# A change to a kernel

A Trainium2 kernel in raw Bass. Each change is traced through the code before it is run; then its result is given, and at the end why.

## The inputs

From the reference program:

~~~python
kernel_name = 'mk_metaformer_d1_conv_nhwc96_1182cf'
_drawn_inputs = setup_inputs
def setup_inputs(seed: int = 0):
    np.random.seed(seed)
    _w = jnp.asarray
    def _rec_inputs():
        import jax
        import jax.numpy as jnp
        _gk = jax.random.key(seed)
        x = 0.0001108 + 1 * jax.random.normal(jax.random.fold_in(_gk, 1), (32, 112, 112, 96), jnp.float32)
        return x
    x = _rec_inputs()
    def _L0_conv_setup():
        import jax, jax.numpy as jnp
        import numpy as np
        CH = 96
        key = jax.random.key(seed)
        x = jax.random.normal(key, (32, 112, 112, CH), dtype=jnp.float32)
        base = jnp.array([[1.0, 0.0, -1.0], [0.0, 1.0, 0.0], [-1.0, 0.0, 1.0]], dtype=jnp.float32)
        kernel = jnp.tile(base[:, :, None, None], (1, 1, 1, CH))
        return {'x': x, 'kernel': kernel}
    _L0_conv_all = _L0_conv_setup()
    _L0_conv_in = {k: v for k, v in _L0_conv_all.items() if k in ('kernel', )}
    del _L0_conv_all
    def _L0_ffn_setup():
        import jax, jax.numpy as jnp
        import numpy as np
        def _float_quantize(x, exp_bits, man_bits):
            bias = 2 ** (exp_bits - 1) - 1
            _, e = jnp.frexp(x)
            e = e - 1
            e = jnp.maximum(e, 1 - bias)
            scale = jnp.exp2((e - man_bits).astype(x.dtype))
            q = jnp.round(x / scale) * scale
            max_val = jnp.asarray((2.0 - 2.0 ** (-man_bits)) * 2.0 ** bias, x.dtype)
            q = jnp.where(jnp.abs(q) > max_val, jnp.sign(q) * jnp.inf, q)
            return jnp.where(x == 0, jnp.zeros_like(x), q)
        EXP_MUL, MAN_MUL = (5, 2)
        EXP_ACC, MAN_ACC = (5, 10)
        q_mul = lambda x: _float_quantize(x, EXP_MUL, MAN_MUL)
        q_acc = lambda x: _float_quantize(x, EXP_ACC, MAN_ACC)
        def _qlinear(x, W, b):
            y = q_acc(jnp.einsum('bsk,nk->bsn', q_mul(x), q_mul(W)))
            return q_acc(y + q_mul(b))
        key = jax.random.key(seed)
        ks = jax.random.split(key, 5)
        n_embd, hidden = (96, 4 * 96)
        B, S = (16, 4096)
        s_in = 1.0 / np.sqrt(n_embd)
        s_h = 1.0 / np.sqrt(hidden)
        return {'x': jax.random.normal(ks[0], (B, S, n_embd), jnp.float32), 'W1': jax.random.normal(ks[1], (hidden, n_embd), jnp.float32) * s_in, 'b1': jax.random.normal(ks[2], (hidden,), jnp.float32) * s_in, 'W2': jax.random.normal(ks[3], (n_embd, hidden), jnp.float32) * s_h, 'b2': jax.random.normal(ks[4], (n_embd,), jnp.float32) * s_h}
    _L0_ffn_all = _L0_ffn_setup()
    _L0_ffn_in = {k: v for k, v in _L0_ffn_all.items() if k in ('W1', 'b1', 'W2', 'b2', )}
    del _L0_ffn_all
    return {
        "x": x,
        "L0_conv_kernel": _L0_conv_in["kernel"],
        "L0_ffn_W1": _L0_ffn_in["W1"],
        "L0_ffn_b1": _L0_ffn_in["b1"],
        "L0_ffn_W2": _L0_ffn_in["W2"],
        "L0_ffn_b2": _L0_ffn_in["b2"],
    }
def setup_inputs(seed=0):
    import zlib
    import numpy as np
    out = dict(_drawn_inputs(seed))
    spreads = {}
    factors = {'L0_ffn_b2': 4.08}
    for name, (base, spread) in spreads.items():
        noise = np.random.default_rng([zlib.crc32(name.encode()), seed]).standard_normal(out[name].shape)
        drawn = base * np.exp(spread * noise) if base else spread * noise
        out[name] = jnp.asarray(drawn.astype(out[name].dtype))
    for name, factor in factors.items():
        out[name] = (out[name] * factor).astype(out[name].dtype)
    return out
~~~

## The kernel

This version passes the check below.

~~~python
from contextlib import ExitStack
import concourse.bass as bass
from concourse import mybir
F32 = mybir.dt.float32
F16 = mybir.dt.float16
BF16 = mybir.dt.bfloat16
F8 = mybir.dt.float8e5
I16 = mybir.dt.int16
U16 = mybir.dt.uint16
ALU = mybir.AluOpType
ACT = mybir.ActivationFunctionType
DY = 3
DX = 3
PAIR = 2
CG = 1
TAPS = PAIR * DX
IMGS = 2
CW = 8
HALF = CW // 2
BAND_RING = 3
NORM_RING = 2
FFN_RING = 7
ACT_COLS = 5
EPS_C = 1e-6
EPS_T = 1e-5
ROUND8 = 2.0 ** 31
def metaformer(nc, x, conv_kernel, w1, b1, w2, b2, bands, out):
    B, H, W, C = x.shape
    HID = w1.shape[0]
    P = 128
    J = HID // P
    CHUNKS = W // CW
    UNIT = IMGS * CHUNKS
    GROUPS = C // PAIR
    NB = C * DX
    TOK = CW * H
    assert W % CW == 0 and C % PAIR == 0 and HID % P == 0 and HALF * H <= 512 and PAIR * IMGS * W <= 512
    assert B % IMGS == 0 and 2 * GROUPS % BAND_RING == 0
    assert 2 * UNIT % NORM_RING == 0 and 2 * UNIT % FFN_RING == 0
    with ExitStack() as ctx:
        def sb(name, shape, dt):
            return ctx.enter_context(nc.sbuf_tensor(name, shape, dt))
        def ps(name, shape, dt=F32):
            return ctx.enter_context(nc.psum_tensor(name, shape, dt))
        def sem(name):
            return ctx.enter_context(nc.semaphore(name))
        images = sb("images", [H, 2, IMGS, C, W], F32)
        xf = sb("xf", [P, FFN_RING, CW, C], F32)
        xn = sb("xn", [H, NORM_RING, CW, C], F32)
        band_ring = sb("band_ring", [H, BAND_RING, TAPS, H], F32)
        hid = sb("hid", [P, 2, J * TOK + P - H], F16)
        xt = sb("xt", [P, 2, TOK // 2], U16)
        xq = sb("xq", [H, 2, HALF, P], BF16)
        y = sb("y", [H, 2, CW, C], F16)
        w1t = sb("w1t", [C, HID], F16)
        w2t = sb("w2t", [P, J, C], F16)
        b1q = sb("b1q", [P, J], F32)
        b2q = sb("b2q", [H, C], F16)
        ident = sb("ident", [P, P], BF16)
        stats = sb("stats", [H, 2, 2, CW, 3], F32)
        std = sb("std", [H, 2, 2, CW], F32)
        rstd = sb("rstd", [H, 2, CW], F32)
        neg_mean = sb("neg_mean", [H, 2, CW], F32)
        eps = sb("eps", [H, 2], F32)
        conv_ps = ps("conv_ps", [P, 2, 512])
        hid_ps = ps("hid_ps", [P, 2, 2, 512])
        xt_ps = ps("xt_ps", [P, 1024], BF16)
        y_ps = ps("y_ps", [P, 512])
        rstd_t = xt_ps[0:H, 512:512 + 2 * CW].bitcast(F32)
        xq_8 = xq[:, :, :, :].bitcast(F8).rearrange("p b v (c o) -> p b v c o", o=2)
        xt_8 = xt[:, :, :].bitcast(F8).rearrange("p b (v h o) -> p b v o h", v=HALF, o=2)
        STAGED_FROM = UNIT
        QUARTERS = 4
        QGROUPS = GROUPS // QUARTERS
        QB = NB // QUARTERS
        band_stage = images[:, 1, :, :, :].rearrange("p i c w -> p (i c w)")[:, 0:2 * QB * H] \
            .rearrange("p (s g n h) -> p s g n h", s=2, g=QGROUPS, h=H)
        xf_flat = xf[:, :, :, :].rearrange("p r w c -> p (r w c)")
        free = [0]
        def staged(parts, n):
            a = xf_flat[0:parts, free[0]:free[0] + n]
            free[0] += n
            assert free[0] <= FFN_RING * CW * C
            return a
        ones = staged(H, 2 * H)
        PARTS = 3
        part_rows = [slice(32 * k, 32 * k + DY) for k in range(PARTS)]
        KP = 32 * (PARTS - 1) + DY
        shift = staged(KP, H).bitcast(BF16)
        is_centre = staged(KP, 1)
        taps_in = staged(KP, NB)
        taps = staged(KP, NB)
        part = staged(KP, NB).bitcast(BF16)[:, 0:NB]
        taps_16 = staged(KP, NB).bitcast(BF16)[:, 0:NB]
        w1f = staged(P, J * C).rearrange("p (j c) -> p j c", j=J)
        w2f = staged(C, HID)
        w_16 = staged(P, HID).bitcast(BF16)[:, 0:HID]
        w_8 = staged(P, HID).bitcast(F8)[:, 0:HID]
        b1_in = staged(P, J)
        b1_8 = staged(P, J).bitcast(F8)[:, 0:J]
        b2_in = staged(H, C)
        b2_8 = staged(H, C).bitcast(F8)[:, 0:C]
        SETUP_COLS = 4
        SETUPS = H // SETUP_COLS
        STEP_SETUPS = 5
        band_ps = [bank[0:H, 0:SETUP_COLS * QB] for bank in (conv_ps[:, 0], conv_ps[:, 1], y_ps)]
        w1_in, w2_in, small_in, taps_sem = sem("w1_in"), sem("w2_in"), sem("small_in"), sem("taps_in")
        consts = sem("consts")
        prep = sem("prep")
        w_mm, w_copied = sem("w_mm"), sem("w_copied")
        band_mm = sem("band_mm")
        band_col = [sem("band_col_dve"), sem("band_col_act")]
        bands_out = [sem(f"bands_out{i}") for i in range(QUARTERS)]
        xn_in = [sem(f"xn_in{i}") for i in range(NORM_RING)]
        xf_in = [sem(f"xf_in{i}") for i in range(FFN_RING)]
        x_out = [sem(f"x_out{i}") for i in range(FFN_RING)]
        band_in = [sem(f"band_in{i}") for i in range(BAND_RING)]
        conv_mm, conv_saved, with_conv = sem("conv_mm"), sem("conv_saved"), sem("with_conv")
        stats_done, std_done, rstd_done, neg_done = sem("stats_done"), sem("std_done"), sem("rstd_done"), sem("neg_done")
        normed = [sem("normed_act"), sem("normed_dve")]
        xq_done, xt_mm, xt_copied = sem("xq_done"), sem("xt_mm"), sem("xt_copied")
        hid_mm, hid_cast, hid_biased, hid_quant = sem("hid_mm"), sem("hid_cast"), sem("hid_biased"), sem("hid_quant")
        y_mm, y_cast, y_biased, summed = sem("y_mm"), sem("y_cast"), sem("y_biased"), sem("summed")
        LOOP = 2 * UNIT
        FFN_AT = UNIT
        CONV_AT = -2
        NORM_AT = -UNIT - 2
        LOOP_AT = FFN_AT + 4
        TOTAL = B * CHUNKS
        LAST = max(0, (TOTAL + NORM_AT - 2 - LOOP_AT) // LOOP)
        END = FFN_AT + TOTAL + 4
        def ffn_in(t):
            return 0 <= t - FFN_AT < TOTAL
        def norm_in(t):
            return 0 <= t - NORM_AT < TOTAL
        def conv_channels(t):
            m, k = divmod(t - CONV_AT, UNIT)
            return range(C * k // UNIT, C * (k + 1) // UNIT) if 0 <= m < B // IMGS else range(0)
        def saved_in(t, lo, hi):
            return [ch // PAIR for ch in conv_channels(t)[lo:hi] if ch % PAIR == PAIR - 1]
        def wait(eng, s, n):
            if not (isinstance(n, int) and n <= 0):
                eng.wait_ge(s, n)
        def chunk_at(e):
            k = e % CHUNKS
            return (e // UNIT) % 2, e // CHUNKS % IMGS, slice(CW * k, CW * k + CW)
        def dma_count(r, e, ring, per=LOOP):
            return (per // ring) * 16 * r + 16 * (e // ring + 1)
        def setups(c, t):
            n = STEP_SETUPS * (t - NORM_AT)
            return range(n, min(n + STEP_SETUPS, QUARTERS * SETUPS)) if c == t and n >= 0 else range(0)
        def run(eng, step):
            for c in range(NORM_AT - 1, LOOP_AT):
                step(0, c, c)
            if LAST:
                with eng.Fori(0, LAST) as r:
                    for c in range(LOOP_AT, LOOP_AT + LOOP):
                        step(r, c, c)
            for c in range(LOOP_AT, END - LOOP * LAST):
                step(LAST, c, LOOP * LAST + c)
        with nc.Block() as block:
            @block.gpsimd
            def _(pool):
                for i, v in enumerate((EPS_T, EPS_C)):
                    op = pool.memset(eps[:, i:i + 1], v)
                op.then_inc(consts, 1)
                pool.memset(ones, 1.0).then_inc(consts, 1)
                pool.memset(ident[:, :], 1.0).then_inc(consts, 1)
                pool.memset(shift, 0.0).then_inc(consts, 1)
                pool.memset(taps_16, 0.0).then_inc(consts, 1)
                pool.wait_ge(consts, 5)
                for k, rows in enumerate(part_rows):
                    if k:
                        pool.wait_ge(consts, 5 + 2 * k)
                    pool.affine_select(out=shift[rows, :], in_=ones[rows, :], pattern=[[1, 2 * H]],
                                       compare_op=ALU.is_equal, fill=0.0, base=-(H - 2),
                                       channel_multiplier=-1).then_inc(consts, 1)
                    pool.affine_select(out=is_centre[rows, :], in_=ones[rows, 0:1], pattern=[[1, 1]],
                                       compare_op=ALU.is_equal, fill=0.0, base=1,
                                       channel_multiplier=-1).then_inc(consts, 1)
                pool.wait_ge(consts, 11)
                pool.affine_select(out=ident[:, :], in_=ident[:, :], pattern=[[1, P]], compare_op=ALU.is_equal,
                                   fill=0.0, base=0, channel_multiplier=-1).then_inc(consts, 1)
                pool.memset(xq[:, :, :, C:P], 0.0).then_inc(consts, 1)
                pool.memset(hid[:, :, J * TOK:], 0.0).then_inc(consts, 1)
                def add_conv(r, c):
                    e = c + 2 - FFN_AT
                    b, i, cols = chunk_at(e)
                    if e % UNIT == 0:
                        wait(pool, conv_saved, GROUPS * (2 * r + e // UNIT + 1))
                    pool.wait_ge(xf_in[e % FFN_RING], dma_count(r, e, FFN_RING))
                    x2 = xf[0:H, e % FFN_RING]
                    pool.tensor_tensor(x2, x2, images[:, b, i, :, cols].rearrange("p c w -> p w c"),
                                       ALU.add).then_inc(with_conv, 1)
                def add_ffn(r, c, t):
                    e = c - 3 - FFN_AT
                    if norm_in(t - 1):
                        wait(pool, normed[1], LOOP * r + c - NORM_AT)
                    wait(pool, y_biased, LOOP * r + e + 1)
                    res = xf[0:H, e % FFN_RING]
                    pool.tensor_tensor(res, res, y[:, e % 2], ALU.add).then_inc(summed, CW)
                def step(r, c, t):
                    if ffn_in(t - 3):
                        add_ffn(r, c, t)
                    if ffn_in(t + 2):
                        add_conv(r, c)
                run(pool, step)
            @block.sync
            def _(sp):
                for rows in part_rows:
                    sp.dma_start(taps_in[rows, :].rearrange("p (d c) -> p d c", d=DX),
                                 conv_kernel.rearrange("y x i c -> y x (i c)")).then_inc(taps_sem, 16)
                sp.dma_start(w1f, w1.rearrange("(j p) c -> p j c", p=P)).then_inc(w1_in, 16)
                with nc.allow_non_contiguous_dma(reason="384 biases, once"):
                    sp.dma_start(b1_in[:, :], b1.rearrange("(j p) -> p j", p=P)).then_inc(small_in, 16)
                sp.dma_start(b2_in, b2.rearrange("(a c) -> a c", a=1).broadcast_to([H, C])).then_inc(small_in, 16)
                sp.dma_start(w2f, w2).then_inc(w2_in, 16)
                def chunk_of(dram, r, e):
                    n, cols = e // CHUNKS, chunk_at(e)[2]
                    if isinstance(r, int):
                        return dram[2 * IMGS * r + n, :, cols, :]
                    return dram[bass.ds(2 * IMGS * r + n, 1), :, cols, :].rearrange("b h w c -> (b h) w c")
                def step(r, c, t):
                    if norm_in(t + 1):
                        e = c + 1 - NORM_AT
                        for s in normed:
                            wait(sp, s, LOOP * r + e - NORM_RING + 1)
                        sp.dma_start(xn[:, e % NORM_RING], chunk_of(x, r, e)).then_inc(xn_in[e % NORM_RING], 16)
                    if ffn_in(t + 3):
                        e = c + 3 - FFN_AT
                        wait(sp, x_out[e % FFN_RING], dma_count(r, e - FFN_RING, FFN_RING))
                    if ffn_in(t - 3):
                        e = c - 3 - FFN_AT
                        wait(sp, summed, CW * (LOOP * r + e + 1))
                        sp.dma_start(chunk_of(out, r, e), xf[0:H, e % FFN_RING]).then_inc(x_out[e % FFN_RING], 16)
                    if ffn_in(t + 3):
                        e = c + 3 - FFN_AT
                        sp.dma_start(xf[0:H, e % FFN_RING], chunk_of(x, r, e)).then_inc(xf_in[e % FFN_RING], 16)
                    for ch in conv_channels(t + 1):
                        if ch % PAIR == 0:
                            n = GROUPS * ((c + 1 - CONV_AT) // UNIT) + ch // PAIR
                            wait(sp, conv_mm, 2 * GROUPS * r + n - BAND_RING + 1)
                            sp.dma_start(band_ring[:, n % BAND_RING], bands[ch // PAIR]) \
                                .then_inc(band_in[n % BAND_RING], 16)
                done = {(SETUPS * (q + 1) - 1) // STEP_SETUPS + NORM_AT: q for q in range(QUARTERS)}
                for c in range(NORM_AT - 1, LOOP_AT):
                    if c == CONV_AT - 1:
                        for s in bands_out:
                            sp.wait_ge(s, 16)
                    step(0, c, c)
                    if c in done:
                        q = done[c]
                        for s in band_col:
                            sp.wait_ge(s, SETUPS // 2 * (q + 1))
                        sp.dma_start(bands[QGROUPS * q:QGROUPS * (q + 1)].rearrange("g h n k -> h g n k"),
                                     band_stage[:, q % 2]).then_inc(bands_out[q], 16)
                if LAST:
                    with sp.Fori(0, LAST) as r:
                        for c in range(LOOP_AT, LOOP_AT + LOOP):
                            step(r, c, c)
                for c in range(LOOP_AT, END - LOOP * LAST):
                    step(LAST, c, LOOP * LAST + c)
                for i in range(FFN_RING):
                    sp.wait_ge(x_out[i], dma_count(0, TOTAL - 1 - (TOTAL - 1 - i) % FFN_RING, FFN_RING))
            @block.tensor
            def _(pe):
                pe.wait_ge(consts, 14)
                pe.wait_ge(prep, 2)
                for j in range(J):
                    mm = pe.matmul(hid_ps[0:C, 0, 0, P * j:P * j + P], w_16[:, C * j:C * j + C], ident[:, :],
                                   start=True, stop=True)
                mm.then_inc(w_mm, 1)
                pe.wait_ge(prep, 4)
                for j in range(J):
                    mm = pe.matmul(hid_ps[:, 1, 0, C * j:C * j + C], w_16[0:C, P * j:P * j + P], ident[0:C, 0:C],
                                   start=True, stop=True)
                mm.then_inc(w_mm, 1)
                pe.wait_ge(prep, 31)
                pe.wait_ge(w_copied, 2)
                def build(n):
                    q, i = divmod(n, SETUPS)
                    if n >= 3:
                        pe.wait_ge(band_col[(n - 3) % 2], (n - 3) // 2 + 1)
                    for a in range(SETUP_COLS):
                        h = SETUP_COLS * i + a
                        mm = pe.matmul(band_ps[n % 3][:, QB * a:QB * (a + 1)], shift[:, H - 1 - h:2 * H - 1 - h],
                                       taps_16[:, QB * q:QB * (q + 1)], start=True, stop=True)
                    mm.then_inc(band_mm, 1)
                def to_channels(r, c):
                    e = c - FFN_AT
                    wait(pe, xq_done, LOOP * r + e + 1)
                    wait(pe, xt_copied, LOOP * r + e)
                    for v in range(HALF):
                        mm = pe.matmul(xt_ps[:, H * v:H * v + H], xq[:, c % 2, v, :], ident[0:H, 0:H],
                                       start=True, stop=True, is_transpose=True)
                    mm.then_inc(xt_mm, 1)
                def ffn1_free(r, c, j):
                    if j == 0:
                        wait(pe, xt_copied, LOOP * r + c - FFN_AT + 1)
                    wait(pe, hid_cast, J * (LOOP * r + c - FFN_AT) + max(0, j - 1))
                def ffn1(r, c, j):
                    k = (J * (c - FFN_AT) + j) % 2
                    for u in range(2):
                        mm = pe.matmul(hid_ps[:, k, u, 0:HALF * H], w1t[:, P * j:P * j + P],
                                       xt_8[0:C, c % 2, HALF // 2 * u:HALF // 2 * (u + 1)], start=True, stop=True)
                    mm.then_inc(hid_mm, 1)
                def ffn2(r, c, u):
                    n = 2 * (LOOP * r + c - FFN_AT) + u
                    if u == 0:
                        wait(pe, hid_quant, LOOP * r + c - FFN_AT + 1)
                    wait(pe, y_cast, n)
                    for w in range(HALF):
                        tok = (HALF * u + w) * H
                        for j in range(J):
                            mm = pe.matmul(y_ps[:, C * w:C * w + C], hid[:, c % 2, TOK * j + tok:TOK * j + tok + P],
                                           w2t[:, j, :], start=(j == 0), stop=(j == J - 1))
                    mm.then_inc(y_mm, 1)
                def conv(r, c, t, ch, next_waits):
                    m = (c - CONV_AT) // UNIT
                    g, i = divmod(ch, PAIR)
                    n = GROUPS * m + g
                    if i == 0:
                        if g == 0:
                            if t == CONV_AT:
                                for s in band_col:
                                    pe.wait_ge(s, QUARTERS * SETUPS // 2)
                            for s in normed:
                                wait(pe, s, LOOP * r + UNIT * (m + 1))
                        wait(pe, conv_saved, 2 * GROUPS * r + n - 1)
                        pe.wait_ge(band_in[n % BAND_RING], dma_count(r, n, BAND_RING, 2 * GROUPS))
                    dst = conv_ps[0:H, n % 2, IMGS * W * i:IMGS * W * (i + 1)].rearrange("p (m w) -> p m w", m=IMGS)
                    for dx in (1, 0, 2):
                        if dx == 2 and next_waits:
                            next_waits()
                        lo, hi = max(0, 1 - dx), min(W, W + 1 - dx)
                        mm = pe.matmul(dst[:, :, lo:hi], band_ring[:, n % BAND_RING, PAIR * dx + i, :],
                                       images[:, m % 2, :, ch, lo + dx - 1:hi + dx - 1], start=(dx == 1),
                                       stop=(dx == 2), skip_group_check=True)
                    if i == PAIR - 1:
                        mm.then_inc(conv_mm, 1)
                def convs(r, c, t, lo, hi, next_waits=None):
                    chans = conv_channels(t)[lo:hi]
                    for ch in chans:
                        conv(r, c, t, ch, next_waits if ch == chans[-1] else None)
                    if next_waits and not len(chans):
                        next_waits()
                def step(r, c, t):
                    now, before = ffn_in(t), ffn_in(t - 1)
                    for n in setups(c, t):
                        build(n)
                    if now:
                        to_channels(r, c)
                    convs(r, c, t, 0, 1, (lambda: ffn1_free(r, c, 0)) if now else None)
                    if now:
                        ffn1(r, c, 0)
                        ffn1(r, c, 1)
                    convs(r, c, t, 1, 3, (lambda: ffn1_free(r, c, 2)) if now else None)
                    if now:
                        ffn1(r, c, 2)
                    if before:
                        ffn2(r, c - 1, 0)
                    convs(r, c, t, 3, C)
                    if before:
                        ffn2(r, c - 1, 1)
                run(pe, step)
            @block.scalar
            def _(act):
                act.wait_ge(w_mm, 1)
                nc.scalar.activation(w1t[:, :], hid_ps[0:C, 0, 0, 0:HID], ACT.Identity).then_inc(w_copied, 1)
                act.wait_ge(w_mm, 2)
                nc.scalar.activation(w2t[:, :, :], hid_ps[:, 1, 0, 0:J * C].rearrange("p (j c) -> p j c", j=J),
                                     ACT.Identity).then_inc(w_copied, 1)
                def build(n):
                    q, i = divmod(n, SETUPS)
                    act.wait_ge(band_mm, n + 1)
                    if q >= 2 and i == 1:
                        act.wait_ge(bands_out[q - 2], 16)
                    nc.scalar.activation(band_stage[:, q % 2, :, :, SETUP_COLS * i:SETUP_COLS * (i + 1)],
                                         band_ps[n % 3].rearrange("p (h g n) -> p g n h", h=SETUP_COLS, n=TAPS),
                                         ACT.Identity).then_inc(band_col[1], 1)
                def copy_xt(r, c):
                    e = c - FFN_AT
                    wait(act, xt_mm, LOOP * r + e + 1)
                    nc.scalar.activation(xt[:, c % 2], xt_ps[:, 0:TOK // 2].bitcast(U16),
                                         ACT.Identity).then_inc(xt_copied, 1)
                def cast_hid(r, c, j):
                    k = (J * (c - FFN_AT) + j) % 2
                    wait(act, hid_mm, J * (LOOP * r + c - FFN_AT) + j + 1)
                    if j == 0:
                        wait(act, y_mm, 2 * (LOOP * r + c - FFN_AT) - 2)
                    nc.scalar.activation(hid[:, c % 2, TOK * j:TOK * (j + 1)].rearrange("p (u n) -> p u n", u=2),
                                         hid_ps[:, k, :, 0:HALF * H], ACT.Identity).then_inc(hid_cast, 1)
                def cast_y(r, c, u):
                    n = 2 * (LOOP * r + c - FFN_AT) + u
                    wait(act, y_mm, n + 1)
                    if u == 0:
                        wait(act, summed, CW * (LOOP * r + c - FFN_AT - 1))
                    nc.scalar.activation(y[:, c % 2, HALF * u:HALF * u + HALF, :],
                                         y_ps[0:H, 0:HALF * C].rearrange("p (w c) -> p w c", c=C),
                                         ACT.Identity).then_inc(y_cast, 1)
                def normalise(r, c):
                    e = c - NORM_AT
                    b, i, cols = chunk_at(e)
                    wait(act, neg_done, LOOP * r + e + 1)
                    wait(act, with_conv, LOOP * r + e - LOOP + 1)
                    if e == STAGED_FROM:
                        for s in bands_out:
                            act.wait_ge(s, 16)
                    for w in range(ACT_COLS):
                        op = nc.scalar.activation(images[:, b, i, :, cols.start + w], xn[:, e % NORM_RING, w, :],
                                                  ACT.Identity, bias=neg_mean[:, c % 2, w:w + 1],
                                                  scale=rstd[:, c % 2, w:w + 1])
                    op.then_inc(normed[0], 1)
                def save_conv(r, c, t, lo, hi):
                    m = (c - CONV_AT) // UNIT
                    for g in saved_in(t, lo, hi):
                        n = GROUPS * m + g
                        wait(act, conv_mm, 2 * GROUPS * r + n + 1)
                        nc.scalar.activation(
                            images[:, m % 2, :, PAIR * g:PAIR * (g + 1), :].rearrange("p i c w -> p c i w"),
                            conv_ps[0:H, n % 2, 0:PAIR * IMGS * W].rearrange("p (c i w) -> p c i w", c=PAIR,
                                                                             i=IMGS),
                            ACT.Identity).then_inc(conv_saved, 1)
                def deviation(r, c, t):
                    wait(act, stats_done, LOOP * r + c - NORM_AT + 1)
                    for i, there in enumerate((ffn_in(t + 1), norm_in(t))):
                        if there:
                            op = nc.scalar.activation(std[:, c % 2, i, :], stats[:, c % 2, i, :, 2], ACT.Sqrt,
                                                      bias=eps[:, i:i + 1], scale=1.0 / C)
                    op.then_inc(std_done, 1)
                def step(r, c, t):
                    now, before, norm = ffn_in(t), ffn_in(t - 1), norm_in(t)
                    for n in setups(c, t):
                        if n % 2:
                            build(n)
                    if ffn_in(t + 1) or norm:
                        deviation(r, c, t)
                    if now:
                        copy_xt(r, c)
                    save_conv(r, c - 1, t - 1, 3, C)
                    if now:
                        cast_hid(r, c, 0)
                    save_conv(r, c, t, 0, 1)
                    if now:
                        cast_hid(r, c, 1)
                    save_conv(r, c, t, 1, 3)
                    if before:
                        cast_y(r, c - 1, 0)
                    if now:
                        cast_hid(r, c, 2)
                    if norm:
                        normalise(r, c)
                    if before:
                        cast_y(r, c - 1, 1)
                run(act, step)
            @block.vector
            def _(dve):
                dve.wait_ge(w1_in, 16)
                dve.tensor_copy(w_8[:, 0:J * C], w1f.rearrange("p j c -> p (j c)"),
                                saturate=False).then_inc(prep, 1)
                dve.wait_ge(prep, 1)
                dve.tensor_copy(w_16[:, 0:J * C], w_8[:, 0:J * C]).then_inc(prep, 1)
                dve.wait_ge(w_mm, 1)
                dve.wait_ge(w2_in, 16)
                dve.tensor_copy(w_8[0:C, :], w2f, saturate=False).then_inc(prep, 1)
                dve.wait_ge(prep, 3)
                dve.tensor_copy(w_16[0:C, :], w_8[0:C, :]).then_inc(prep, 1)
                dve.wait_ge(taps_sem, 16 * PARTS)
                dve.wait_ge(consts, 14)
                for rows in part_rows:
                    tv = taps[rows, :].rearrange("p (g d i) -> p d g i", d=DX, i=PAIR)
                    ti = taps_in[rows, :].rearrange("p (d g i) -> p d g i", d=DX, i=PAIR)
                    lo = GROUPS // 2
                    for d in range(DX):
                        for half in range(2):
                            gs = slice(lo * half, lo * (half + 1))
                            if d == 1:
                                op = dve.tensor_scalar(tv[:, d, gs], ti[:, d, gs], is_centre[rows, :], None, ALU.add)
                            else:
                                op = dve.tensor_copy(tv[:, d, gs], ti[:, d, gs])
                            op.then_inc(prep, 1)
                steps = 4 + 2 * DX * PARTS
                for k in range(PARTS):
                    dve.wait_ge(prep, steps)
                    for rows in part_rows[k:]:
                        dst = taps_16 if rows is part_rows[k] else part
                        dve.tensor_copy(dst[rows, :], taps[rows, :]).then_inc(prep, 1)
                        steps += 1
                    dve.wait_ge(prep, steps)
                    for rows in part_rows[k + 1:]:
                        dve.tensor_tensor(taps[rows, :], taps[rows, :], part[rows, :], ALU.subtract).then_inc(prep, 1)
                        steps += 1
                dve.wait_ge(small_in, 32)
                dve.tensor_copy(b1_8[:, :], b1_in[:, :], saturate=False).then_inc(prep, 1)
                dve.tensor_copy(b2_8, b2_in, saturate=False).then_inc(prep, 1)
                dve.wait_ge(prep, 33)
                dve.tensor_copy(b1q[:, :], b1_8[:, :]).then_inc(prep, 1)
                dve.tensor_copy(b2q[:, :], b2_8).then_inc(prep, 1)
                def build(n):
                    q, i = divmod(n, SETUPS)
                    dve.wait_ge(band_mm, n + 1)
                    if q >= 2 and i == 0:
                        dve.wait_ge(bands_out[q - 2], 16)
                    dve.tensor_copy(band_stage[:, q % 2, :, :, SETUP_COLS * i:SETUP_COLS * (i + 1)],
                                    band_ps[n % 3].rearrange("p (h g n) -> p g n h", h=SETUP_COLS, n=TAPS)) \
                        .then_inc(band_col[0], 1)
                def add_bias(r, c, j):
                    n = J * (LOOP * r + c - FFN_AT) + j
                    wait(dve, hid_cast, n + 1)
                    part_j = hid[:, c % 2, TOK * j:TOK * (j + 1)]
                    dve.tensor_scalar(part_j, part_j, b1q[:, j:j + 1], None, ALU.add).then_inc(hid_biased, 1)
                def quantise(r, c):
                    n = LOOP * r + c - FFN_AT
                    wait(dve, hid_biased, J * n + J)
                    bits = hid[:, c % 2, 0:J * TOK]
                    dve.tensor_scalar(bits.bitcast(U16), bits.bitcast(I16), ROUND8, -ROUND8, ALU.add,
                                      ALU.add).then_inc(hid_quant, 1)
                def moments(i, c, src):
                    for w in range(0, CW, 2):
                        op = dve.bn_stats(stats[:, c % 2, i, w:w + 2, :].rearrange("p w s -> p (w s)"),
                                          src[:, w:w + 2, :].rearrange("p w c -> p c w"))
                    return op
                def statistics(r, c, t):
                    if norm_in(t):
                        e = c - NORM_AT
                        wait(dve, normed[0], LOOP * r + e - 1)
                        wait(dve, normed[1], LOOP * r + e - 1)
                        dve.wait_ge(xn_in[e % NORM_RING], dma_count(r, e, NORM_RING))
                        op = moments(1, c, xn[:, e % NORM_RING])
                    if ffn_in(t + 1):
                        e = c + 1 - FFN_AT
                        wait(dve, with_conv, LOOP * r + e + 1)
                        wait(dve, xq_done, LOOP * r + e - 1)
                        op = moments(0, c, xf[0:H, e % FFN_RING])
                    op.then_inc(stats_done, 1)
                def add_y_bias(r, c):
                    wait(dve, y_cast, 2 * (LOOP * r + c - FFN_AT) + 2)
                    dve.tensor_tensor(y[:, c % 2], y[:, c % 2], b2q[:, :].unsqueeze(1).broadcast_to([H, CW, C]),
                                      ALU.add).then_inc(y_biased, 1)
                def invert(r, c, t):
                    k = LOOP * r + c - NORM_AT
                    if ffn_in(t + 1):
                        wait(dve, xt_copied, LOOP * r + c - FFN_AT + 1 if ffn_in(t) else 0)
                    wait(dve, std_done, k + 1)
                    if ffn_in(t + 1):
                        op = dve.reciprocal(rstd_t, std[:, c % 2, 0])
                    if norm_in(t):
                        op = dve.reciprocal(rstd[:, c % 2], std[:, c % 2, 1])
                    op.then_inc(rstd_done, 1)
                    dve.wait_ge(rstd_done, k + 1)
                    if norm_in(t):
                        dve.scalar_tensor_tensor(out=neg_mean[:, c % 2, :], in0=stats[:, c % 2, 1, :, 1], scalar=-1.0,
                                                 in1=rstd[:, c % 2], op0=ALU.mult, op1=ALU.mult) \
                            .then_inc(neg_done, 1)
                def scale(r, c):
                    e = c - FFN_AT
                    for w in range(CW):
                        op = dve.scalar_tensor_tensor(
                            out=xq_8[:, c % 2, w // 2, 0:C, w % 2], in0=xf[0:H, e % FFN_RING, w, :],
                            scalar=stats[:, (c - 1) % 2, 0, w, 1:2], in1=rstd_t[:, w:w + 1].broadcast_to([H, C]),
                            op0=ALU.subtract, op1=ALU.mult, saturate=False)
                    op.then_inc(xq_done, 1)
                def normalise(r, c):
                    e = c - NORM_AT
                    b, i, cols = chunk_at(e)
                    wait(dve, with_conv, LOOP * r + e - LOOP + 1)
                    if e == STAGED_FROM:
                        for s in bands_out:
                            dve.wait_ge(s, 16)
                    for w in range(ACT_COLS, CW):
                        op = dve.tensor_scalar(images[:, b, i, :, cols.start + w], xn[:, e % NORM_RING, w, :],
                                               stats[:, c % 2, 1, w, 1:2], rstd[:, c % 2, w:w + 1],
                                               ALU.subtract, ALU.mult)
                    op.then_inc(normed[1], 1)
                def step(r, c, t):
                    now, before, after, norm = ffn_in(t), ffn_in(t - 1), ffn_in(t + 1), norm_in(t)
                    if after or norm:
                        statistics(r, c, t)
                    for n in setups(c, t):
                        if n % 2 == 0:
                            build(n)
                    if now:
                        scale(r, c)
                    if before:
                        for j in range(J):
                            add_bias(r, c - 1, j)
                        quantise(r, c - 1)
                    if after or norm:
                        invert(r, c, t)
                    if ffn_in(t - 2):
                        add_y_bias(r, c - 2)
                    if norm:
                        normalise(r, c)
                run(dve, step)
_INS = ["x", "L0_conv_kernel", "L0_ffn_W1", "L0_ffn_b1", "L0_ffn_W2", "L0_ffn_b2"]
def kernel(**inputs):
    import numpy as np
    import concourse.bacc as bacc
    from concourse.bass_utils import run_bass_kernel_spmd
    nc = bacc.Bacc("TRN2", target_bir_lowering=False, num_devices=1,
                   dynamic_dma_scratch_size=1024)
    arrays, args = {}, []
    for name in _INS:
        a = np.ascontiguousarray(inputs[name])
        arrays[f"in_{name}"] = a
        args.append(nc.dram_tensor(f"in_{name}", a.shape, mybir.dt.from_np(a.dtype), kind="ExternalInput").ap())
    H, C = inputs["x"].shape[1], inputs["x"].shape[3]
    bands = nc.dram_tensor("bands", (C // CG // 2, H, TAPS * CG, H), F32, kind="Internal").ap()
    out = nc.dram_tensor("out", inputs["x"].shape, F32, kind="ExternalOutput").ap()
    metaformer(nc, *args, bands, out)
    r = run_bass_kernel_spmd(nc, [arrays], core_ids=[0])
    return r.results[0]["out"]
~~~

## The check

Each version is built for the chip and then run in the instruction-level simulator with its race detector on. The run must end, and the outputs must be finite and agree with the reference within bounds. A version can fail by a data race, a semaphore race, a deadlock, NaN or inf, wrong values, a read of memory that it has not written, or a refusal by the build. The simulator fills memory that was never written with NaN and refuses most reads of bytes that still belong to an earlier tile. The race detector takes semaphore waits and drains, with what follows from them, as order. Queue order serves between TensorE's matmuls and transposes, except in the row-tile case below; on another engine it does not order a compute instruction's write after an earlier compute instruction's read, whatever the distance. It also counts as data races, when nothing orders them, two engines on one PSUM bank and 32-partition quadrant, reads included; two matmuls from different row tiles of one tiling mode into one bank and quadrant; and two Pool instructions in which different Q7 cores both read or both write the same 16 partitions, the cores being counted from each operand's start partition. A wait on an engine's compute instruction covers its earlier compute instructions. Most reads of SBUF or PSUM bytes last written under another tensor's name are refused, padding included.

## Change 1, to the kernel above

~~~diff
--- before.py
+++ after.py
@@ -21,6 +21,7 @@
 NORM_RING = 2
 FFN_RING = 7
 ACT_COLS = 5
+ACT_FIRST = 2
 EPS_C = 1e-6
 EPS_T = 1e-5
 ROUND8 = 2.0 ** 31
@@ -117,6 +118,7 @@
         band_in = [sem(f"band_in{i}") for i in range(BAND_RING)]
         conv_mm, conv_saved, with_conv = sem("conv_mm"), sem("conv_saved"), sem("with_conv")
         stats_done, std_done, rstd_done, neg_done = sem("stats_done"), sem("std_done"), sem("rstd_done"), sem("neg_done")
+        rstd_t_done = sem("rstd_t_done")
         normed = [sem("normed_act"), sem("normed_dve")]
         xq_done, xt_mm, xt_copied = sem("xq_done"), sem("xt_mm"), sem("xt_copied")
         hid_mm, hid_cast, hid_biased, hid_quant = sem("hid_mm"), sem("hid_cast"), sem("hid_biased"), sem("hid_quant")
@@ -398,19 +400,21 @@
                     nc.scalar.activation(y[:, c % 2, HALF * u:HALF * u + HALF, :],
                                          y_ps[0:H, 0:HALF * C].rearrange("p (w c) -> p w c", c=C),
                                          ACT.Identity).then_inc(y_cast, 1)
-                def normalise(r, c):
+                def normalise(r, c, lo, hi):
                     e = c - NORM_AT
                     b, i, cols = chunk_at(e)
-                    wait(act, neg_done, LOOP * r + e + 1)
-                    wait(act, with_conv, LOOP * r + e - LOOP + 1)
-                    if e == STAGED_FROM:
-                        for s in bands_out:
-                            act.wait_ge(s, 16)
-                    for w in range(ACT_COLS):
+                    if lo == 0:
+                        wait(act, neg_done, LOOP * r + e + 1)
+                        wait(act, with_conv, LOOP * r + e - LOOP + 1)
+                        if e == STAGED_FROM:
+                            for s in bands_out:
+                                act.wait_ge(s, 16)
+                    for w in range(lo, hi):
                         op = nc.scalar.activation(images[:, b, i, :, cols.start + w], xn[:, e % NORM_RING, w, :],
                                                   ACT.Identity, bias=neg_mean[:, c % 2, w:w + 1],
                                                   scale=rstd[:, c % 2, w:w + 1])
-                    op.then_inc(normed[0], 1)
+                    if hi == ACT_COLS:
+                        op.then_inc(normed[0], 1)
                 def save_conv(r, c, t, lo, hi):
                     m = (c - CONV_AT) // UNIT
                     for g in saved_in(t, lo, hi):
@@ -438,18 +442,20 @@
                     if now:
                         copy_xt(r, c)
                     save_conv(r, c - 1, t - 1, 3, C)
+                    if norm:
+                        normalise(r, c, 0, ACT_FIRST)
                     if now:
                         cast_hid(r, c, 0)
                     save_conv(r, c, t, 0, 1)
                     if now:
                         cast_hid(r, c, 1)
                     save_conv(r, c, t, 1, 3)
+                    if now:
+                        cast_hid(r, c, 2)
                     if before:
                         cast_y(r, c - 1, 0)
-                    if now:
-                        cast_hid(r, c, 2)
                     if norm:
-                        normalise(r, c)
+                        normalise(r, c, ACT_FIRST, ACT_COLS)
                     if before:
                         cast_y(r, c - 1, 1)
                 run(act, step)
@@ -537,21 +543,17 @@
                     wait(dve, y_cast, 2 * (LOOP * r + c - FFN_AT) + 2)
                     dve.tensor_tensor(y[:, c % 2], y[:, c % 2], b2q[:, :].unsqueeze(1).broadcast_to([H, CW, C]),
                                       ALU.add).then_inc(y_biased, 1)
-                def invert(r, c, t):
+                def invert_c(r, c):
                     k = LOOP * r + c - NORM_AT
-                    if ffn_in(t + 1):
-                        wait(dve, xt_copied, LOOP * r + c - FFN_AT + 1 if ffn_in(t) else 0)
                     wait(dve, std_done, k + 1)
-                    if ffn_in(t + 1):
-                        op = dve.reciprocal(rstd_t, std[:, c % 2, 0])
-                    if norm_in(t):
-                        op = dve.reciprocal(rstd[:, c % 2], std[:, c % 2, 1])
-                    op.then_inc(rstd_done, 1)
+                    dve.reciprocal(rstd[:, c % 2], std[:, c % 2, 1]).then_inc(rstd_done, 1)
                     dve.wait_ge(rstd_done, k + 1)
-                    if norm_in(t):
-                        dve.scalar_tensor_tensor(out=neg_mean[:, c % 2, :], in0=stats[:, c % 2, 1, :, 1], scalar=-1.0,
-                                                 in1=rstd[:, c % 2], op0=ALU.mult, op1=ALU.mult) \
-                            .then_inc(neg_done, 1)
+                    dve.scalar_tensor_tensor(out=neg_mean[:, c % 2, :], in0=stats[:, c % 2, 1, :, 1], scalar=-1.0,
+                                             in1=rstd[:, c % 2], op0=ALU.mult, op1=ALU.mult).then_inc(neg_done, 1)
+                def invert_t(r, c, t):
+                    wait(dve, xt_copied, LOOP * r + c - FFN_AT + 1 if ffn_in(t) else 0)
+                    wait(dve, std_done, LOOP * r + c - NORM_AT + 1)
+                    dve.reciprocal(rstd_t, std[:, c % 2, 0]).then_inc(rstd_t_done, 1)
                 def scale(r, c):
                     e = c - FFN_AT
                     for w in range(CW):
@@ -574,6 +576,8 @@
                     op.then_inc(normed[1], 1)
                 def step(r, c, t):
                     now, before, after, norm = ffn_in(t), ffn_in(t - 1), ffn_in(t + 1), norm_in(t)
+                    if now:
+                        wait(dve, rstd_t_done, LOOP * r + c - FFN_AT + 1)
                     if after or norm:
                         statistics(r, c, t)
                     for n in setups(c, t):
@@ -581,12 +585,14 @@
                             build(n)
                     if now:
                         scale(r, c)
+                    if norm:
+                        invert_c(r, c)
                     if before:
                         for j in range(J):
                             add_bias(r, c - 1, j)
                         quantise(r, c - 1)
-                    if after or norm:
-                        invert(r, c, t)
+                    if after:
+                        invert_t(r, c, t)
                     if ffn_in(t - 2):
                         add_y_bias(r, c - 2)
                     if norm:
~~~

### Trace

1. Hunks in order.
 - `ACT_FIRST = 2` is a new constant.
 - `rstd_t_done` is a new semaphore.
 - ACT `normalise` takes `lo, hi`. Waits run only for `lo == 0`, `normed[0]` rises only at `hi == ACT_COLS`. It touches `images`, `xn`, `neg_mean`, `rstd`.
 - ACT `step`: columns 0-1 go before `cast_hid(…, 0)`, `cast_hid(…, 2)` moves ahead of `cast_y(c-1, 0)`, columns 2-4 stay late. PSUM: `hid_ps`, `y_ps`.
 - `invert` splits into `invert_c` (`rstd`, `neg_mean`, `rstd_done`, `neg_done`) and `invert_t` (`rstd_t` in the `xt_ps` bank, `rstd_t_done`).
 - DVE `step`: a wait on `rstd_t_done` at the top, `invert_c` after `scale`, `invert_t` where `invert` stood.

2. Constants: UNIT 28, FFN_AT 28, CONV_AT -2, NORM_AT -30, LOOP 56, LOOP_AT 32, TOTAL 448. LAST = (448-30-2-32)//56 = 6. END = 480, so the tail runs c = 32..143 with t = 336+c. Norm steps are t = -30..417. `ffn_in(t+1)` holds for t = 27..474.

3. Does `rstd_t_done` count correctly? The increment is in `invert_t`, first at c = 27 (count 1). The wait at c = 28 is 28-28+1 = 1; at c = 32, r = 0 it is 5, and increments came at 27..31, five. At t = 475 the wait is 448, with increments at 27..474, 448. Only DVE increments it, once per step. The counts close.

4. Does `rstd_done` still count? It now rises only on norm steps, and the wait is k+1 with k = c+30. At c = -30 that is 1; at t = 417 it is 448. After that `invert_c` is not called. `neg_done` has the same steps as before. `std_done` rises on every step from -30 to 474, and both new functions wait for c+31, which matches. When both run in one step the second wait is already met.

5. Does `scale(c)` read a settled `rstd_t`? The old explicit wait after the reciprocals is gone for that operand. The Trainium skill's VectorE page warns that the DRAIN does not make a same-engine read-after-write safe. Here `wait(dve, rstd_t_done, …)` stands before `statistics` and so before `scale`, which closes it. Its other operand `stats[(c-1)%2, 0]` was written in step c-1, and `invert_t(c-1)` waited for `std_done`, which follows `stats_done`.

6. PSUM bank of `xt_ps`: PE transposes, ACT copies, DVE writes and reads `rstd_t`. `to_channels(c)` waits for `xq_done` of chunk c, so after all DVE reads. `copy_xt` waits for `xt_mm`. `invert_t(c)` waits for `xt_copied >= c-28+1`. PE's next transposes wait for `xq_done` of c+1, which follows that reciprocal. At c = 27 the wait is 0 and nothing has used the bank. The same chain releases `rstd_t` for overwriting and `xq[c%2]` for the write two steps later. No overlap is left.

7. Is `rstd[c%2]` or `neg_mean[c%2]` overwritten early, now that `invert_c` is earlier? The readers are both `normalise(c-2)`. `statistics(c)` waits for `normed[0] >= e-1` and `normed[1] >= e-1`, with e = c+30, so steps through c-2 are complete. `normed[0]` rises on column 4, and a wait on it covers columns 0-3. The DVE read of `rstd` and `stats` in the neg_mean instruction is behind `neg_done`, which ACT waited for before incrementing `normed[0]`. Closed.

8. `std[c%2]`: ACT rewrites it in `deviation(c)` after `stats_done` of c. That increment comes from a DVE instruction later than both reciprocals of c-2, and a wait covers the earlier ones. `stats[c%2, 0]` is last read by `scale(c-1)`; `xq_done >= c-28` in `statistics(c)` is exactly that. ACT's read of `stats` in c-2 is covered by the `std_done` waits, in norm-only steps through `invert_c` and in the tail through `invert_t`.

9. DVE `normalise(c)` reads `rstd[c%2]` and the mean in `stats[c%2, 1]`. `dve.wait_ge(rstd_done, k + 1)` in `invert_c` covers the first and the `std_done` wait the second. ACT's columns 0-1 wait for `neg_done`, behind the reciprocal. Columns 2-4 follow in the same stream, past that wait.

10. Are `images` bytes overwritten too early by columns 0-1? Try c = 26: e = 56, `with_conv >= 1`, from Pool `add_conv(26)` on chunk 0, which waits for `conv_saved >= 48`. The last group of m = 0 ends at channel 95, index 3 of step 25 (channels 92..95), so it is saved by `save_conv(r, c - 1, t - 1, 3, C)` in step 26. Placed after the new normalise this would be a deadlock; the code has it before. At c = 54 the same holds with 96. The `STAGED_FROM` wait is at e = 28, c = -2, in the `lo == 0` part; the 112 setups end at c = -8, so SP has issued all stores of bands.

11. Does the early normalise close another cycle? PE `ffn1(c, 2)` now needs `cast_hid(c, 0)`, which is behind `neg_done(c)` and `with_conv` of step c. `neg_done(c)` needs `statistics(c)`, `scale(c)` and `deviation(c)`; none needs PE's step c except setup builds. In setup steps PE needs only copies of builds n-3, and ACT makes its own before `deviation`.
 `with_conv` needs Pool `add_ffn(c)`: DVE `normalise(c-1)` and `add_y_bias` of step c-1, which needs `cast_y` from ACT step c-2. `xf_in` was issued by SP in step c-1, after `summed` from Pool step c-1. Nothing points forward.

12. Moving `invert_c` before `add_bias(c-1)`: it waits for `deviation(c)`, ahead of ACT's blocking work. DVE then needs `hid_cast` of c-1, all from ACT step c-1. `quantise(c-1)` follows, releasing PE `ffn2(c-1, 0)`. No circle.

13. Moving `cast_hid(c, 2)` before `cast_y(c-1, 0)`: PE issues `ffn1(r, c, 2)` before `ffn2(r, c - 1, 0)`, so `hid_mm` arrives first. `ffn1_free` for j = 2 needs 3e+1 casts, supplied by j = 0. PE's second half waits for `y_cast` n from `cast_y(c-1, 0)`, which still precedes `cast_y(c-1, 1)`. `hid_ps` reuse waits for 3e or 3e+1 casts as before. `hid[c%2]` is freed by `y_mm >= 2e-2` at j = 0.

14. PE convs against `save_conv(c, 0, 1)`, now behind the normalise: a group starting at index 1 or 2 needs group n-2, which ended in step c-1 and is saved before the normalise. One starting at index 3 needs a group ending at index 0, and its conv is issued after `ffn1(…, 2)`. ACT reaches that save without that conv. No circle.

15. Legality: operands are those of the old code, all starting at partition 0, so no pair of SBUF inputs differs in quadrant. One semaphore more stays below the 256 on the core, of which some are reserved. No memory is added, and arithmetic is unchanged.

16. The riskiest new access is the read of `rstd_t` in `scale` without the old wait inside `invert`; `wait(dve, rstd_t_done, LOOP * r + c - FFN_AT + 1)` closes it. The likeliest deadlock, columns 0-1 against `conv_saved` at c = 26, is closed by the preceding `save_conv(r, c - 1, …)`. No fault was found, so a pass is expected.

Verdict before the run: it passes the check (chance of passing: 92 in 100).

### Result

The version passed the check. It also gave the right result on a Trainium2 chip.

## Why change 1 passed

A near version deadlocked:

~~~text
DeadlockException: Deadlock detected!
simulate(): machine quiescent with 17 timeline(s) still parked — deadlock:
  core 0 I-1417: parked on SemWait { wait: SyncWait { sync_type: semaphore, id: 142, ant_name: Some("normed_act"), wait_mode: sem_ge_imm, wait_value: Some(57), wait_reg: None }, receive_overhead_ns: 0 }
  core 0 I-15387: parked on SemWait { wait: SyncWait { sync_type: semaphore, id: 136, ant_name: Some("with_conv"), wait_mode: sem_ge_imm, wait_value: Some(1), wait_reg: None }, receive_overhead_ns: 8 }
[cut]
~~~

From that version to this one:

~~~diff
--- before.py
+++ after.py
@@ -442,7 +442,7 @@
                     if now:
                         copy_xt(r, c)
+                    save_conv(r, c - 1, t - 1, 3, C)
                     if norm:
                         normalise(r, c, 0, ACT_FIRST)
-                    save_conv(r, c - 1, t - 1, 3, C)
                     if now:
                         cast_hid(r, c, 0)
~~~

The riskiest move puts columns 0-1 of ACT's `normalise` ahead of the casts, because `wait(act, with_conv, LOOP * r + e - LOOP + 1)` moves with them.

At c = 26, e = 56 and that wait is 1. The first increment comes from Pool's `add_conv(26)`, which first needs `conv_saved` at 48. The first image pair ends in step 25 with channels 92..95. Channel 95 has index 3, so group 47 is saved only by step 26's `save_conv(r, c - 1, t - 1, 3, C)`. In the passing version that call stands before `normalise(r, c, 0, ACT_FIRST)`.

The near version swaps these two calls. ACT waits for `with_conv`, Pool waits for `conv_saved`, and the 48th save lies behind ACT's wait. The message shows `with_conv` parked at 1, likely ACT's wait, though DVE has equal ones. It also shows `normed_act` parked at 57, the count that ACT's step 26 would have made; that is likely SP's wait before its load at c = 27.

The deciding rule comes from the code: each engine runs its stream in order, so a wait must not precede the increment it depends on.

The new `rstd_t_done` wait guards `scale` separately. A run without it is not run.

The trace in hindsight. The forecast was right, and step 10 decided it: it named c = 26, the 48 saves, channel 95 at index 3, and said that the save placed after the new normalise would deadlock. The near run confirms this. Recounted: LAST = 384 // 56 = 6; `rstd_t_done` reaches 448 at t = 474 and is waited for at 448 at t = 475; at c = 54 the waits are `with_conv` 29 and `conv_saved` 96; the setups end at c = -8. The pass settles, in the simulator, the doubts about cycles in steps 11 to 14 and about ordering in steps 5 to 9. The chip run gave the right result as well.

To carry over. When a block with its waits moves earlier on an engine's stream, follow each wait through the other engines back to that same engine, and check at the buffer hand-over step that the increment it needs is issued before the moved block.
